# A change to a kernel

A Trainium2 kernel in Tile. Each change is traced through the code before it is run; then its result is given, and at the end why.

## The inputs

From the reference program:

~~~python
kernel_name = 'mk_conv_attn_hybrid_d2_conv_nhwc128_221a8e'
~~~

The reference program's inputs, by name, type and shape:

~~~text
x: float32 [4, 48, 48, 128]
L0_conv_in_proj_w: float32 [512, 128]
L0_conv_conv_w: float32 [256, 1, 3, 3]
L0_conv_conv_b: float32 [256]
L0_conv_x_proj_w: float32 [4, 40, 256]
L0_conv_dt_proj_w: float32 [4, 256, 8]
L0_conv_dt_proj_b: float32 [4, 256]
L0_conv_A_logs: float32 [1024, 16]
L0_conv_Ds: float32 [1024]
L0_conv_norm_g: float32 [256]
L0_conv_norm_b: float32 [256]
L0_conv_out_proj_w: float32 [128, 256]
L1_ffn_sigma: float32 [16]
L1_ffn_phi: float32 [4096, 16]
L1_ffn_M_u: float32 [4, 3, 128, 128]
L1_ffn_M_phi_plus: float32 [4, 16, 128, 128]
L1_ffn_M_phi_minus: float32 [4, 16, 128, 128]
L1_ffn_log_weights: float32 [4]
L1_ffn_gumbel: float32 [4]
~~~

## The kernel

This version passes the check below. Parts that the changes do not touch are left out, as marked.

~~~python
from collections import deque
from contextlib import ExitStack
import concourse.bass as bass
import concourse.tile as tile
from concourse import mybir
from concourse.masks import make_identity
from concourse._compat import with_exitstack
F32 = mybir.dt.float32
AF = mybir.ActivationFunctionType
ALU = mybir.AluOpType
AX = mybir.AxisListType
PSUM = bass.MemoryType.PSUM
DRAM = bass.MemoryType.DRAM
P = 128
B, H, W, C = 4, 48, 48, 128
L = H * W
NJ = L // 256
NT = L // P
D, NS, R, K = 256, 16, 8, 4
NH = D // P
CH = 384
NC = L // CH
NB = CH // P
RW = CH // W
KF = 16
NF = 4
LA = L // 2
SEGS = [(0, 144, 3), (144, 288, 2), (288, 576, 1), (576, 1152, 0)]
# ... lines 29 to 45 stand in the diff
    const = ctx.enter_context(tc.tile_pool(name="const", bufs=1))
    l0 = ctx.enter_context(tc.tile_pool(name="l0", bufs=1))
    st = ctx.enter_context(tc.tile_pool(name="st", bufs=1))
    dram = ctx.enter_context(tc.tile_pool(name="dram", bufs=1, space=DRAM))
    psum = ctx.enter_context(tc.tile_pool(name="psum", bufs=1, space=PSUM))
    nc.scalar.add_instruction(mybir.InstLoadActFuncSet(
        name=nc.get_next_instruction_name(), act_func_set_id=LN_EXP_SET))
    def bank(name):
        return psum.tile([P, 512], F32, tag="as", name=name, bufs=3)
    def scratch(name):
        return psum.tile([P, 512], F32, tag="da", name=name, bufs=3)
    ident = const.tile([P, P], F32, name="ident")
    make_identity(nc, ident)
    mhalf = const.tile([P, NT], F32, name="mhalf")
# ... lines 60 to 62 left out
    def transpose(dst, src, start=True, stop=True):
        n = src.shape[0]
        nc.tensor.matmul(dst, src, ident[:n, :n], is_transpose=True, start=start, stop=stop)
    def load(name, shape, src):
        t = const.tile(shape, F32, name=name)
        nc.sync.dma_start(t, src)
        return t
    win = load("win", [P, 2 * D], a["in_proj_wT"])
    cw = load("cw", [P, NH, 9], a["conv_w"].rearrange("(h p) t -> p h t", p=P))
    cb = load("cb", [P, NH], a["conv_b"].rearrange("(h p) -> p h", p=P))
    xw = load("xw", [P, NH, 2, P], a["x_proj_wT"].rearrange("(h p) q r -> p h q r", p=P))
    dtw = load("dtw", [P, 2, D], a["dt_proj"])
    A = load("A", [P, K, NH, NS], a["A_logs"].rearrange("(k h p) n -> p k h n", p=P, h=NH))
    Dk = load("Dk", [P, K, NH], a["Ds"].rearrange("(k h p) -> p k h", p=P, h=NH))
    ng = load("ng", [P, NH], a["norm_g"].rearrange("(h p) -> p h", p=P))
    nb = load("nb", [P, NH], a["norm_b"].rearrange("(h p) -> p h", p=P))
    ow = load("ow", [P, NH, C], a["out_proj_wT"].rearrange("(h p) c -> p h c", p=P))
    nc.scalar.activation(A, A, AF.Exp)
    nc.vector.tensor_scalar_mul(A, A, -1.0)
    dsum = const.tile([P, NH], F32, name="dsum")
# ... lines 83 to 88 stand in the diff
    nc.vector.memset(gmean, 0.25)
    nc.gpsimd.affine_select(gmean, gmean, pattern=[[-4, C // 4], [0, 4]], compare_op=ALU.is_ge,
                            fill=0.0, base=0, channel_multiplier=1)
    nc.gpsimd.affine_select(gmean, gmean, pattern=[[4, C // 4], [0, 4]], compare_op=ALU.is_ge,
                            fill=0.0, base=3, channel_multiplier=-1)
    gmean = gmean.rearrange("p g c -> p (g c)")
    carry = const.tile([P, NH, NS], F32, name="carry")
    xpad = [const.tile([P, RW + 2, W + 2], F32, name=f"xpad{i}") for i in range(2)]
# ... lines 97 to 103 stand in the diff
        v = t if k % 2 == 0 else t.rearrange("p h w -> p w h")
        return v[:, c * RW:(c + 1) * RW, :]
# ... lines 106 to 111 stand in the diff
    bT = [x[:, :nbt].rearrange("p (c j r n) -> p c j r n", c=NC, j=NB, r=2) for x in spare]
    duTs = [x[:, nbt + i * CH:nbt + (i + 1) * CH] for x in spare for i in range(4)]
    dAs = [st.tile([P, NJ, 2, C], F32, tag="t", name="dAs0").rearrange("p J f c -> p (J f c)"),
           st.tile([P, L + 2], F32, tag="xnT", name="dAs1"), st.tile([P, L], F32, tag="acc", name="dAs2")]
    dAs = [x[:, i * CH:(i + 1) * CH] for x in dAs for i in range(NC)]
    def take(ring):
        ring.append(ring.pop(0))
        return ring[-1]
    def on_pool(b, n, h):
        return (n, h) in (HEAD_C if b == 0 else BODY_C)
    def in_pairs(b, n):
        return n // 2 in PAIRS[b]
    def sigmoid(e, v):
# ... lines 125 to 151 stand in the diff
        nc.vector.tensor_tensor(g[:, 1:2], mv[:, 0:1], g[:, 0:1], ALU.subtract)
        nc.vector.scalar_tensor_tensor(g[:, 2:3], g[:, 1:2], g[:, 1:2], mv[:, 1:2], ALU.mult, ALU.add)
        ps = scratch(f"gv{b}")
# ... lines 155 to 163 stand in the diff
                nc.scalar.mul(dg[:, t], ident, cw[:, 0, t:t + 1])
        for c in range(NC):
# ... lines 166 to 184 stand in the diff
                else:
                    nc.vector.tensor_scalar(as3(v), windows[0], cw[:, h, 0:1], cb[:, h:h + 1], ALU.mult, ALU.add)
                    for t in range(1, 9):
                        nc.vector.scalar_tensor_tensor(as3(v), windows[t], cw[:, h, t:t + 1], as3(v),
                                                       ALU.mult, ALU.add)
                e = l0.tile([P, CH], F32, tag="e", bufs=2, name=f"se{b}_{h}_{c}")
                sigmoid(e, v)
                nc.gpsimd.tensor_tensor(xc[h][:, c * RW:(c + 1) * RW, :], as3(e), as3(v), ALU.mult)
                yield
# ... lines 194 to 197 left out
                for _ in prep(b, 0, 0, firsts[b]):
                    pass
            if b > 0 and c == 2:
                preparing = prep(b, 0, 0, firsts[b])
# ... lines 202 to 212 stand in the diff
                sigmoid(e, v)
                nc.vector.tensor_tensor(e, e, v, ALU.mult)
                nc.sync.dma_start(zs_d[:, h, c * CH:(c + 1) * CH], e)
                yield
    def x_proj(b, q, c):
        cs = slice(c * CH, (c + 1) * CH)
        ps = scratch(f"xp{b}_{q}_{c}")
        for h in range(NH):
            nc.tensor.matmul(ps[:, :CH], xw[:, h, q, :], in_order(begun[b][0][h], q, c),
                             start=(h == 0), stop=(h == NH - 1))
        xd = l0.tile([P, CH], F32, tag="yt", bufs=3, name=f"xd{b}_{q}_{c}")
        nc.scalar.activation(xd, ps[:, :CH], AF.Identity, bias=ones)
        nc.sync.dma_start(xd_d[b][q][:, cs], xd)
        if b == 0:
            ps = scratch(f"bt{b}_{q}_{c}")
# ... lines 228 to 230 left out
    def prep(b, k, c, res):
        q, r0 = k % 2, 64 * (k // 2)
        cs = slice(c * CH, (c + 1) * CH)
        xr = l0.tile([P, CH], F32, tag="xr", bufs=2, name=f"xr{b}_{k}_{c}")[r0:r0 + R + 1]
        nc.sync.dma_start(xr, xd_d[b][q][r0:r0 + R + 1, cs])
        yield
        for h in range(NH):
# ... lines 238 to 247 left out
            nc.vector.scalar_tensor_tensor(w, u, 1.0, e, ALU.subtract, ALU.subtract)
            nc.vector.tensor_tensor(w, r, w, ALU.subtract)
            dt = l0.tile([P, CH], F32, tag=f"dt{h}", bufs=2, name=f"dt{b}_{k}_{c}_{h}")
            nc.scalar.activation(dt, u, AF.Ln)
            nc.gpsimd.tensor_tensor(dt, dt, w, ALU.add)
            du = l0.tile([P, CH], F32, tag=f"du{h}", bufs=2, name=f"du{b}_{k}_{c}_{h}")
            nc.gpsimd.tensor_tensor(as3(du), as3(dt), in_order(begun[b][0][h], k, c), ALU.mult)
            res[h] = dt, du, take(duTs) if b == 0 else None
            yield
        if b == 0:
            yield
            for h in range(NH):
                ps = scratch(f"dut{b}_{k}_{c}_{h}")
                for j in range(NB):
# ... lines 262 to 276 stand in the diff
        for j in range(NB):
            stats = l0.tile([P, NH, 6], F32, tag="est", bufs=2, name=f"est{b}_{c}_{j}")
            for h in range(NH):
                nc.vector.bn_stats(stats[:, h], pl[h][:, j * P:(j + 1) * P])
            nc.vector.bn_aggr(mv[:, j], stats)
        rs = l0.tile([P, NB], F32, tag="ers", bufs=2, name=f"ers{b}_{c}")
        nc.vector.tensor_scalar_add(rs, mv[:, :, 1], 1e-5)
        nc.gpsimd.tensor_tensor(rs, rs, mhalf[:, :NB], ALU.pow)
        yield
        zs = [l0.tile([P, CH], F32, tag="e", bufs=2, name=f"zr{b}_{c}_{h}") for h in range(NH)]
        yg = []
        for h in range(NH):
            nc.sync.dma_start(zs[h], zs_d[:, h, cs])
            for j in range(NB):
                js = slice(j * P, (j + 1) * P)
                nc.vector.tensor_scalar(pl[h][:, js], pl[h][:, js], mv[:, j, 0:1], rs[:, j:j + 1],
                                        ALU.subtract, ALU.mult)
            ps = scratch(f"eb{b}_{c}_{h}")
            for j in range(NB):
                transpose(ps[:, j * P:(j + 1) * P], pl[h][:, j * P:(j + 1) * P])
            g = l0.tile([P, CH], F32, tag="u", bufs=2, name=f"yg{b}_{c}_{h}")
            nc.scalar.activation(g, ps[:, :CH], AF.Identity, scale=ng[:, h:h + 1], bias=nb[:, h:h + 1])
            nc.gpsimd.tensor_tensor(g, g, zs[h], ALU.mult)
            yg.append(g)
            yield
        ps = scratch(f"eo{b}_{c}")
        for j in range(NB):
            for h in range(NH):
                nc.tensor.matmul(ps[:, j * C:(j + 1) * C], yg[h][:, j * P:(j + 1) * P], ow[:, h, :],
                                 start=(h == 0), stop=(h == NH - 1))
        xf = xt.rearrange("p j c -> p (j c)")
        nc.vector.tensor_tensor(xf, xf, ps[:, :NB * C], ALU.add)
        nc.sync.dma_start(t_d[b].rearrange("(j p) c -> p j c", p=P)[:, rows], xt)
        yield
    ORDER = [(k, c) for k in (0, 1, 3, 2) for c in (range(NC) if k < 2 else reversed(range(NC)))]
    def unit(b, k, c, n, h, dt, du, duT, bB, bC, dB):
        name = f"{b}_{k}_{c}_{n}_{h}"
        rev = k >= 2
        first, last = (NC - 1, 0) if rev else (0, NC - 1)
# ... lines 316 to 326 left out
        nc.scalar.activation(dA, dt, AF.Exp, scale=A[:, k, h, n:n + 1])
# ... lines 328 to 342 left out
    def layer0():
        side, ahead = deque(), deque()
        def step(queue):
            while queue:
                try:
                    next(queue[0])
                    return
                except StopIteration:
                    queue.popleft()
        def finish(queue):
            while queue:
                step(queue)
        waiting, ends, side_y = [], [], [None] * NH
        def add_up(keep):
            while len(waiting) > keep:
                s, y, h, start, stop, more = waiting.pop(0)
                for j in range(NB):
                    transpose(y[:, j * P:(j + 1) * P], s[:, j * P:(j + 1) * P], start and j == 0,
# ... lines 361 to 387 stand in the diff
            next(start0)
# ... lines 389 to 403 stand in the diff
                                x_proj(b, 1, j)
                        if n == PREP:
                            preparing = prep(b, *ORDER[i + 1], ready)
                        if n >= PREP and n % 2 == 0:
                            next(preparing, None)
                        if n == NS // 2 and i + 2 == len(ORDER) and 0 < b < B - 1:
                            ahead.append(prologue(b + 1))
                    src = xd_d[b][q].rearrange("(r s n) l -> r s n l", r=2, s=4)[rev, 2:, n, c * CH:(c + 1) * CH]
                    bB = dB = None
                    if b == 0 and n in HEAD_PE:
                        dB = st.tile([P, NB, P], F32, tag="U", bufs=5, name=f"dB{b}_{k}_{c}_{n}")
                        for j in range(NB):
                            nc.scalar.mul(dB[:, j], ident, bT[q][:, c, j, rev, n:n + 1])
# ... lines 417 to 423 stand in the diff
                        pair = in_pairs(b, n)
                        if pair and n % 2 == 0:
                            held[h] = s
                            continue
                        if pair:
                            nc.gpsimd.tensor_tensor(held[h], held[h], s, ALU.add)
# ... lines 430 to 442 stand in the diff
            finish(ahead)
            done[0] = b + 1
            if b == 0:
                for _ in prologue(1):
                    yield 0.002
    def weights():
        sm = lambda n, w: st.tile([P, w], F32, tag=f"w_{n}", name=n)
# ... lines 450 to 454 left out
        nc.vector.tensor_scalar(lg, lg, m[:, 0:1], None, ALU.subtract)
# ... lines 456 to 462 left out
        for i in range(NF):
            nc.vector.tensor_tensor(hard[:, i:i + 1], hard[:, i:i + 1], m[:, 1:2], ALU.mult)
            nc.vector.tensor_tensor(m[:, 1:2], m[:, 1:2], hard[:, i:i + 1], ALU.subtract)
        nc.vector.tensor_sub(wts, hard, lg)
        nc.vector.tensor_add(wts, wts, lg)
        sg, quarter = sm("sg", KF), sm("quarter", KF)
        nc.sync.dma_start(sg, a["sigma"].partition_broadcast(P))
        nc.vector.memset(quarter, 0.25)
        nc.gpsimd.tensor_tensor(sg, sg, quarter, ALU.pow)
        ws = st.tile([P, KF, NF], F32, tag="w_ws", name="ws")
        for i in range(NF):
            nc.vector.tensor_scalar_mul(ws[:, :, i], sg, wts[:, i:i + 1])
# ... lines 475 to 499 stand in the diff
            for i in range(1, NF):
                nc.vector.scalar_tensor_tensor(dst[:, i], src[:, i], w[:, i:i + 1], dst[:, i - 1],
                                               ALU.mult, ALU.add)
        for k in range(KF):
            mp, ms = (st.tile([P, TT], F32, tag="tt", bufs=4, name=f"{x}{k}")[:, :2 * NF * C].rearrange(
# ... lines 505 to 507 left out
            nc.gpsimd.tensor_tensor(ms[:, 0], mp[:, 0], mp[:, 1], ALU.add)
            nc.gpsimd.tensor_tensor(ms[:, 1], mp[:, 0], mp[:, 1], ALU.subtract)
            G = st.tile([P, 2, NF, C], F32, tag="G", bufs=2, name=f"Gw{k}")
            for q in range(2):
                mix(G[:, q], ms[:, q], ws[:, k])
            nc.sync.dma_start(G_d[k], G)
            yield
        for j in range(3):
            mu = st.tile([P, TT], F32, tag="tt", bufs=4, name=f"mu{j}")[:, :NF * C].rearrange("p (i e) -> p i e", i=NF)
            nc.sync.dma_start(mu, a["M_u"][:, j].rearrange("i d e -> d i e"))
            G = st.tile([P, 2, NF, C], F32, tag="G", bufs=2, name=f"Gu{j}")
# ... lines 519 to 522 left out
    GT = 2 * GJ
    def norm_tokens(name, src, dst, g):
        s3, d3 = (t.rearrange("p J f c -> p (J f) c")[:, g * GT:(g + 1) * GT] for t in (src, dst))
        stats = st.tile([P, GT, 6], F32, tag="ln_st", bufs=2, name=f"{name}_st{g}")
# ... lines 527 to 535 left out
    def begin1(b, g):
        if b not in norms:
            norms[b] = (st.tile([P, NJ, 2, C], F32, tag="t", name=f"t{b}"),
                        st.tile([P, NJ, 2, C], F32, tag="xn", bufs=2, name=f"xn{b}"),
                        st.tile([P, L + 2], F32, tag="xnT", name=f"xnT{b}"))
        t, xn, xnT = norms[b]
# ... lines 542 to 553 left out
    def attention(b, t, xn, xnT):
        xn, tf = (x.rearrange("p J f c -> p (J f) c") for x in (xn, t))
        sums = st.tile([P, NT, NC + 1], F32, tag="sums", name=f"sums{b}")
        oT = st.tile([P, L], F32, tag="acc", name=f"oT{b}")
        for c in range(NC):
# ... lines 559 to 561 left out
            for m in range(NT + 1):
# ... lines 563 to 565 left out
                    p = st.tile([P, CH], F32, tag="U", bufs=5, name=f"p{b}_{c}_{m}")
# ... lines 567 to 570 left out
                yield 1.28
            nc.scalar.copy(oT[:, cs], po[:, :CH])
        nc.vector.tensor_reduce(sums[:, :, NC:], sums[:, :, :NC], AX.X, ALU.add)
        nc.vector.reciprocal(sums[:, :, NC], sums[:, :, NC])
        for c in range(NC):
            ps = bank(f"otr{b}_{c}")
            for j in range(NB):
                transpose(ps[:, j * P:(j + 1) * P], oT[:, (c * NB + j) * P:(c * NB + j + 1) * P])
            for j in range(NB):
                m = c * NB + j
                nc.vector.scalar_tensor_tensor(tf[:, m], ps[:, j * P:(j + 1) * P], sums[:, m, NC:], tf[:, m],
                                               ALU.mult, ALU.add)
            yield 0.32
# ... lines 584 to 657 stand in the diff
        uT = st.tile([P, L + 2], F32, tag="xnT", name=f"uT{b}").rearrange("p (f a) -> p f a", f=2)
        nc.vector.memset(uT[:, :, 0:1], 0.0)
        for g in range(NJ // GJ):
            norm_tokens(f"u{b}", t, u, g)
            for J in range(g * GJ, (g + 1) * GJ):
                ps = bank(f"utr{b}_{J}")
                for f in range(2):
                    transpose(ps[:, f * P:(f + 1) * P], u[:, J, f, :])
                nc.scalar.copy(uT[:, :, 1 + J * P:1 + (J + 1) * P], ps[:, :256].rearrange("c (f p) -> c f p", f=2))
            yield 0.64
        acc = st.tile([P, 2, LA], F32, tag="acc", name=f"acc{b}")
        Gu = [st.tile([P, 2, NF, C], F32, tag="G", bufs=2, name=f"Gu{b}_{i}") for i in range(2)]
        nc.sync.dma_start(Gu[0], Gu_d[:, 0:2])
        nc.sync.dma_start(Gu[1][:, 0], Gu_d[:, 2])
        for f in range(2):
            for c in range(LA // CH):
                c0 = c * CH
                ps = bank(f"ar{b}_{f}_{c}")
                for j in range(NB):
                    transpose(ps[:, j * P:(j + 1) * P], t[:, c * NB + j, f, :], start=(j == 0), stop=False)
                for lo, hi, s in segments(c0, c0 + CH):
                    for j in range(3):
                        g, back = (f + j) % 2, (j + 1 - f) // 2
                        nc.tensor.matmul(ps[:, lo - c0:hi - c0], Gu[j // 2][:, j % 2, s, :],
                                         uT[:, g, 1 + lo - back:1 + hi - back], start=False,
# ... lines 683 to 727 stand in the diff
                            yield 10.0
# ... lines 729 to 762 stand in the diff
            while done[0] <= b:
                yield None
            if b not in norms:
                for g in range(NJ // GJ):
                    for _ in begin1(b, g):
                        yield b
            t, xn, xnT = norms[b]
            w = 0.0
            for i, x in enumerate(attention(b, t, xn, xnT)):
# ... lines 772 to 774 left out
                yield b + w / T1
# ... lines 776 to 792 left out
    for _ in second:
        pass
def kernel(**inputs):
# ... lines 796 to 799 left out
    l0, l1 = "L0_conv_", "L1_ffn_"
# ... lines 801 to 809 left out
    phi = np.zeros((KF, 2, LA + P), np.float32)
# ... lines 811 to 841 left out
~~~

## The check

Each version is built for the chip and then run in the instruction-level simulator with its race detector on. The run must end, and the outputs must be finite and agree with the reference within bounds. A version can fail by a data race, a semaphore race, a deadlock, NaN or inf, wrong values, a read of memory that it has not written, or a refusal by the build. The simulator fills memory that was never written with NaN and refuses most reads of bytes that still belong to an earlier tile. Tile gives a tile its slot at its first write; tiles of one tag take their slots in the order in which the code first writes them, while other ready work may be reordered; a deadlock over slots is found when the kernel is built.

## Change 1, to the kernel above

~~~diff
--- before.py
+++ after.py
@@ -29,17 +29,23 @@
 LN_EXP_SET = 6
 SHIFT = -64.0
 RATE = 0.7
-TT = LA + 1
-SB = 12
+NCB = 5
+NEAR = 2 * CH + 1
+FAR = 2 * NCB * (P + 1)
+TT = FAR + CH + 1
+SB = 10
 HEAD_PE = {n for n in range(NS) if n % 8 not in (0, 3, 6)}
 HEAD_C = {(n, 1) for n in range(NS) if n % 8 != 7}
 BODY_C = set()
 PAIRS = [set(), set(), {0, 2, 4, 6}, {0, 2, 4, 6}]
 FAST = {(3, k) for k in range(0, KF, 2)} | {(2, k) for k in range(10, KF, 2)}
-AHEAD = 3
+AHEAD = 6
 TAPS_PE = 2
+ZSTEP = 16
+YBACK = 10
 PREP = 2
-LAG = 9
+NBC = 5
+LAG = 7
 @with_exitstack
 def hybrid_kernel(ctx: ExitStack, tc: tile.TileContext, a: dict, out: bass.AP):
     nc = tc.nc
@@ -83,6 +89,9 @@
     nc.vector.tensor_add(dsum, Dk[:, 0], Dk[:, 1])
     nc.vector.tensor_add(dsum, dsum, Dk[:, 2])
     nc.vector.tensor_add(dsum, dsum, Dk[:, 3])
+    skip = const.tile([P, NH, P], F32, name="skip")
+    for h in range(NH):
+        nc.vector.tensor_scalar_mul(skip[:, h], ident, dsum[:, h:h + 1])
     ones = const.tile([P, 1], F32, name="ones")
     nc.vector.tensor_add(ones, ident[:, R:R + 1], ident[:, 64 + R:65 + R])
     gmean = const.tile([P, C // 4, 4], F32, name="gmean")
@@ -97,7 +106,8 @@
     for t in xpad:
         nc.vector.memset(t, 0.0)
     t_d = [dram.tile([L, C], F32, name=f"t{b}") for b in range(B)]
-    comb_d = dram.tile([KF * 2, 12, 2 * P], F32, name="comb_d")
+    comb_d = dram.tile([KF * 2, 3 * NCB, 2 * P], F32, name="comb_d")
+    y_d = [dram.tile([L, D], F32, name=f"y{i}_d") for i in range(3)]
     G_d = dram.tile([KF, P, 2, NF, C], F32, name="G_d")
     Gu_d = dram.tile([P, 3, NF, C], F32, name="Gu_d")
     def in_order(t, k, c):
@@ -106,6 +116,7 @@
     def as3(t):
         return t.rearrange("p (r w) -> p r w", w=W)
     begun, firsts, xd_d, done, norms = {}, {}, {}, [0], {}
+    later = deque()
     spare = [st.tile([P, NJ, 2, C], F32, tag="xn", bufs=2, name=f"spare{q}").rearrange("p J f c -> p (J f c)")
              for q in range(2)]
     nbt = NC * NB * 2 * NS
@@ -125,27 +136,33 @@
         nc.scalar.activation(e, v, AF.Exp, scale=-1.0)
         nc.scalar.activation(e, e, AF.Ln, bias=1.0)
         nc.scalar.activation(e, e, AF.Exp, scale=-1.0)
+    def x_columns(b, lo, hi, space, name):
+        n = (hi - lo) * W
+        J = 3 if n == CH else 4
+        xt = l0.tile([P, 4, C], F32, tag="xt", bufs=2, name=f"x{name}{b}_{lo}")[:n // J, :J]
+        nc.sync.dma_start(xt, a["x"][b, lo * W:hi * W].rearrange("(j p) c -> p j c", p=n // J))
+        ps = space(f"xtr{name}{b}_{lo}")
+        for j in range(J):
+            transpose(ps[:, j * n // J:(j + 1) * n // J], xt[:, j])
+        return ps[:, :n]
+    def x_normed(b, g, *rows):
+        ps = x_columns(b, *rows)
+        x = l0.tile([P, (RW + 2) * W], F32, tag="xn", bufs=2, name=f"xn{rows[-1]}{b}_{rows[0]}")[:, :ps.shape[1]]
+        nc.scalar.activation(x, ps, AF.Identity, scale=g[:, 3:4], bias=g[:, 4:5])
+        return x
     def prologue(b):
         zs_d = dram.tile([P, NH, L], F32, tag="zs", bufs=2, name=f"zs{b}")
         xc = [l0.tile([P, H, W], F32, tag=f"xc{h}", name=f"xc{b}_{h}") for h in range(NH)]
         begun[b] = xc, zs_d
         firsts[b] = {}
         xd_d[b] = [dram.tile([P, L], F32, tag=f"xd{q}", bufs=2, name=f"xd{b}_{q}") for q in range(2)]
-        xT = l0.tile([P, L], F32, tag="xT", name=f"xT{b}")
-        src = a["x"][b].rearrange("(j p) c -> p j c", p=P)
         stats = l0.tile([P, NC, 6], F32, tag="gst", name=f"gst{b}")
         for c in range(NC):
-            xt = l0.tile([P, NB, C], F32, tag="xt", bufs=2, name=f"xt{b}_{c}")
-            nc.sync.dma_start(xt, src[:, c * NB:(c + 1) * NB])
-            ps = scratch(f"xtr{b}_{c}")
-            for j in range(NB):
-                transpose(ps[:, j * P:(j + 1) * P], xt[:, j])
-            nc.scalar.copy(xT[:, c * CH:(c + 1) * CH], ps[:, :CH])
-            nc.vector.bn_stats(stats[:, c], xT[:, c * CH:(c + 1) * CH])
+            nc.vector.bn_stats(stats[:, c], x_columns(b, c * RW, (c + 1) * RW, scratch, "s"))
             yield
         mv = l0.tile([P, 2], F32, tag="gmv", name=f"gmv{b}")
         nc.vector.bn_aggr(mv, stats)
-        g = l0.tile([P, 4], F32, tag="gg", name=f"gg{b}")
+        g = l0.tile([P, 5], F32, tag="gg", name=f"gg{b}")
         ps = scratch(f"gm{b}")
         nc.tensor.matmul(ps[:, 0:1], gmean, mv[:, 0:1], start=True, stop=True)
         nc.vector.tensor_copy(g[:, 0:1], ps[:, 0:1])
@@ -155,9 +172,9 @@
         nc.tensor.matmul(ps[:, 0:1], gmean, g[:, 2:3], start=True, stop=True)
         nc.vector.tensor_scalar_add(g[:, 3:4], ps[:, 0:1], 1e-5)
         nc.gpsimd.tensor_tensor(g[:, 3:4], g[:, 3:4], mhalf[:, 0:1], ALU.pow)
-        nc.vector.tensor_scalar(xT, xT, g[:, 0:1], g[:, 3:4], ALU.subtract, ALU.mult)
+        nc.vector.tensor_scalar(g[:, 4:5], g[:, 0:1], g[:, 3:4], -1.0, ALU.mult, ALU.mult)
         yield
-        dg = None
+        dg, space = None, scratch if b else bank
         if b == 0:
             dg = st.tile([P, TT], F32, tag="tt", bufs=4, name="dg")[:, :9 * P].rearrange("p (t c) -> p t c", t=9)
             for t in range(9):
@@ -166,19 +183,21 @@
             for h in range(NH):
                 xp = xpad[h]
                 lo, hi = max(0, c * RW - 1), min(H, (c + 1) * RW + 1)
+                if h == 0:
+                    x = x_normed(b, g, lo, hi, space, "w")
                 if c == 0:
                     nc.vector.memset(xp[:, 0:1, :], 0.0)
                 if c == NC - 1:
                     nc.vector.memset(xp[:, RW + 1:RW + 2, :], 0.0)
-                ps = scratch(f"ip{b}_{h}_{c}")
+                ps = space(f"ip{b}_{h}_{c}")
                 n = (hi - lo) * W
-                nc.tensor.matmul(ps[:, :n], win[:, h * P:(h + 1) * P], xT[:, lo * W:hi * W], start=True, stop=True)
+                nc.tensor.matmul(ps[:, :n], win[:, h * P:(h + 1) * P], x, start=True, stop=True)
                 r = lo - (c * RW - 1)
                 nc.scalar.copy(xp[:, r:r + hi - lo, 1:W + 1], as3(ps[:, :n]))
                 v = l0.tile([P, CH], F32, tag="w", bufs=3, name=f"v{b}_{h}_{c}")
                 windows = [xp[:, t // 3:t // 3 + RW, t % 3:t % 3 + W] for t in range(9)]
                 if dg is not None and h == 0 and c >= TAPS_PE:
-                    ps = scratch(f"cv{b}_{h}_{c}")
+                    ps = space(f"cv{b}_{h}_{c}")
                     for t in range(9):
                         nc.tensor.matmul(ps[:, :CH], dg[:, t], windows[t], start=(t == 0), stop=(t == 8))
                     nc.scalar.activation(v, ps[:, :CH], AF.Identity, bias=cb[:, h:h + 1])
@@ -202,11 +221,13 @@
             if b > 0 and c >= 2:
                 next(preparing, None)
         x_proj(b, 0, NC - 1)
-        for h in range(NH):
-            for c in range(NC):
+        later.append(gate(b, g, zs_d))
+    def gate(b, g, zs_d):
+        for c in range(NC):
+            x = x_normed(b, g, c * RW, (c + 1) * RW, scratch, "z")
+            for h in range(NH):
                 ps = scratch(f"z{b}_{h}_{c}")
-                nc.tensor.matmul(ps[:, :CH], win[:, D + h * P:D + (h + 1) * P], xT[:, c * CH:(c + 1) * CH],
-                                 start=True, stop=True)
+                nc.tensor.matmul(ps[:, :CH], win[:, D + h * P:D + (h + 1) * P], x, start=True, stop=True)
                 v = l0.tile([P, CH], F32, tag="w", bufs=3, name=f"zv{b}_{h}_{c}")
                 nc.scalar.copy(v, ps[:, :CH])
                 e = l0.tile([P, CH], F32, tag="e", bufs=2, name=f"ze{b}_{h}_{c}")
@@ -262,15 +283,23 @@
                     transpose(ps[:, j * P:(j + 1) * P], res[h][1][:, j * P:(j + 1) * P])
                 nc.scalar.copy(res[h][2], ps[:, :CH])
                 yield
-    def epilogue(b, c, y, zs_d):
+    def y_rows(i, c, h):
+        return y_d[i].rearrange("(j p) (h d) -> p h j d", p=P, h=NH)[:, h, c * NB:(c + 1) * NB]
+    def y_back(b, i, c):
+        yr = [l0.tile([P, CH], F32, tag="yr", bufs=4, name=f"yr{b}_{i}_{c}_{h}") for h in range(NH)]
+        for h in range(NH):
+            nc.sync.dma_start(yr[h].rearrange("p (j d) -> p j d", j=NB), y_rows(i, c, h))
+        return yr
+    def epilogue(b, c, y, others, zs_d):
         cs = slice(c * CH, (c + 1) * CH)
         rows = slice(c * NB, (c + 1) * NB)
-        xt = l0.tile([P, NB, C], F32, tag="xt", bufs=2, name=f"xr{b}_{c}")
+        xt = l0.tile([P, NB, C], F32, tag="xe", name=f"xr{b}_{c}")
         nc.sync.dma_start(xt, a["x"][b].rearrange("(j p) c -> p j c", p=P)[:, rows])
         pl = []
         for h in range(NH):
             yl = l0.tile([P, CH], F32, tag="yt", bufs=3, name=f"yl{b}_{c}_{h}")
-            nc.scalar.copy(yl, y[h][:, :CH])
+            nc.vector.tensor_tensor(yl, y[h][:, :CH], others[0][h], ALU.add)
+            nc.gpsimd.tensor_tensor(yl, yl, others[1][h], ALU.add)
             pl.append(yl)
         yield
         mv = l0.tile([P, NB, 2], F32, tag="emv", bufs=2, name=f"emv{b}_{c}")
@@ -361,27 +390,30 @@
                               stop and j == NB - 1)
                 if start and more is not None:
                     for j in range(NB):
-                        transpose(y[:, j * P:(j + 1) * P], more[:, j * P:(j + 1) * P], False, False)
+                        nc.tensor.matmul(y[:, j * P:(j + 1) * P], more[:, j * P:(j + 1) * P], skip[:, h],
+                                         start=False, stop=False)
                 if stop:
                     ends.pop(0)(h)
-        def end_of(b, k, c, y, ya, xc):
+        def end_of(b, k, c, y, others):
             def end(h):
                 if k == ORDER[-1][0]:
                     side_y[h] = y[h]
                     if h == NH - 1:
-                        side.append(epilogue(b, c, list(side_y), begun[b][1]))
+                        side.append(epilogue(b, c, list(side_y), others, begun[b][1]))
                     return
                 yt = l0.tile([P, CH], F32, tag="yt", bufs=3, name=f"yt{b}_{k}_{c}_{h}")
-                nc.scalar.copy(yt, y[h][:, :CH])
-                ps = scratch(f"yb{b}_{k}_{c}_{h}")
-                for j in range(NB):
-                    transpose(ps[:, j * P:(j + 1) * P], yt[:, j * P:(j + 1) * P])
-                v = in_order(ya[h], k, c)
-                if k == ORDER[0][0]:
-                    nc.vector.scalar_tensor_tensor(v, in_order(xc[h], k, c), dsum[:, h:h + 1], as3(ps[:, :CH]),
-                                                   ALU.mult, ALU.add)
-                else:
-                    nc.vector.tensor_tensor(v, v, as3(ps[:, :CH]), ALU.add)
+                if k < 2:
+                    nc.scalar.copy(yt, y[h][:, :CH])
+                    nc.sync.dma_start(y_rows(k, c, h), yt.rearrange("p (j d) -> p j d", j=NB))
+                    return
+                nc.vector.tensor_tensor(yt, y[h][:, :CH], others[0][h], ALU.add)
+                by_column = y_d[2].rearrange("(r w) (h d) -> w r h d", w=W, h=NH)
+                for i in range(RW):
+                    for j in range(NB):
+                        lo, hi = max(i * H, j * P), min((i + 1) * H, (j + 1) * P)
+                        if lo < hi:
+                            nc.sync.dma_start(by_column[c * RW + i, lo - i * H:hi - i * H, h],
+                                              yt[lo - j * P:hi - j * P, j * P:(j + 1) * P])
             return end
         start0 = prologue(0)
         for _ in range(NC + 1 + AHEAD * NH):
@@ -389,15 +421,17 @@
         ahead.append(start0)
         for b in range(B):
             xc = begun[b][0]
-            ya = [l0.tile([P, H, W], F32, tag=f"ya{h}", name=f"ya{b}_{h}") for h in range(NH)]
             ready = None
             for i, (k, c) in enumerate(ORDER):
                 now, ready, preparing = firsts[b] if i == 0 else ready, {}, None
                 q, rev = k % 2, k // 2
                 y = [psum.tile([P, 512], F32, tag=f"y{h}", name=f"y{b}_{k}_{c}_{h}") for h in range(NH)]
-                ends.extend([end_of(b, k, c, y, ya, xc)] * NH)
+                others = []
+                ends.extend([end_of(b, k, c, y, others)] * NH)
                 held = {}
                 for n in range(NS):
+                    if n == YBACK and k >= 2:
+                        others.extend(y_back(b, x, c) for x in ((1,) if k == 3 else (0, 2)))
                     if i + 1 < len(ORDER):
                         if n == 0 and ORDER[i + 1] == (1, 0):
                             for j in range(NC):
@@ -417,7 +451,7 @@
                     else:
                         bB = l0.tile([P, CH], F32, tag="bB", bufs=3, name=f"bB{b}_{k}_{c}_{n}")
                         nc.sync.dma_start(bB, src[0].partition_broadcast(P))
-                    bC = l0.tile([P, CH], F32, tag="bC", bufs=6, name=f"bC{b}_{k}_{c}_{n}")
+                    bC = l0.tile([P, CH], F32, tag="bC", bufs=NBC, name=f"bC{b}_{k}_{c}_{n}")
                     nc.sync.dma_start(bC, src[1].partition_broadcast(P))
                     for h in range(NH):
                         s = unit(b, k, c, n, h, *now[h], bB, bC, dB)
@@ -430,13 +464,15 @@
                             s = held[h]
                         more = None
                         if k == ORDER[-1][0]:
-                            more = ya[h].rearrange("p h w -> p (h w)")[:, c * CH:(c + 1) * CH]
+                            more = xc[h].rearrange("p h w -> p (h w)")[:, c * CH:(c + 1) * CH]
                         waiting.append((s, y[h], h, n == 0 or (pair and n == 1), n == NS - 1, more))
                         add_up(LAG)
                     step(side)
                     step(ahead)
                     if n % 2 or b == 0:
                         step(ahead)
+                    if n % ZSTEP == ZSTEP - 1:
+                        step(later)
                     yield 1.0 / (NS * len(ORDER))
             add_up(0)
             finish(side)
@@ -475,25 +511,32 @@
         ph = st.tile([P, TT], F32, tag="tt", bufs=4, name="ph")[:2 * KF, :LA]
         nc.sync.dma_start(ph, a["phi"].rearrange("k q l -> (k q) l")[:, :LA])
         lag = lambda m: ph[:, LA - P * (m + 1):LA - P * (m - 1)]
-        both = st.tile([P, TT], F32, tag="tt", bufs=4, name="both")[:2 * KF, :3 * 2 * P].rearrange(
-            "p (j c) -> p j c", j=3)
+        both = st.tile([P, TT], F32, tag="tt", bufs=4, name="both")[:2 * KF, :6 * 2 * P].rearrange(
+            "p (j c) -> p j c", j=6)
         nc.vector.tensor_copy(both[:, 0], lag(3))
         nc.vector.tensor_tensor(both[:, 0, :P], both[:, 0, :P], ph[:, LA - P:], ALU.add)
         for i in (1, 2):
             nc.vector.tensor_tensor(both[:, i], lag(i), lag(3 + i), ALU.add)
+        v, w, m = (both[:, i] for i in range(3, 6))
+        stt = nc.vector.scalar_tensor_tensor
         for i in range(3):
-            comb = st.tile([P, TT], F32, tag="tt", bufs=4, name=f"comb{i}")[:2 * KF, :6 * P].rearrange(
-                "p (j c) -> p j c", j=3)
+            comb = st.tile([P, TT], F32, tag="tt", bufs=4, name=f"comb{i}")[:2 * KF, :NCB * 2 * P].rearrange(
+                "p (j c) -> p j c", j=NCB)
             if i < 2:
-                at = {d: lag(3 * i + 3 + d) for d in range(-2, 3)}
+                d = [lag(3 * i + 1 + x) for x in range(5)]
             else:
-                at = {-2: lag(1), -1: lag(2), 0: both[:, 0], 1: both[:, 1], 2: both[:, 2]}
-            for j, (x, y, z) in enumerate(((2, 1, 0), (0, -1, 1), (-2, -1, 0))):
-                nc.vector.tensor_tensor(comb[:, j], at[x], at[y], ALU.subtract)
-                nc.vector.tensor_tensor(comb[:, j], comb[:, j], at[z], ALU.subtract)
-            nc.sync.dma_start(comb_d[:, 3 * i:3 * i + 3], comb)
-        nc.sync.dma_start(comb_d[:, 9], lag(2))
-        nc.sync.dma_start(comb_d[:, 10:12], both[:, :2])
+                d = [lag(1), lag(2), both[:, 0], both[:, 1], both[:, 2]]
+            nc.vector.tensor_tensor(v, d[1], d[3], ALU.subtract)
+            nc.vector.tensor_tensor(w, d[2], d[3], ALU.subtract)
+            stt(m, v, -0.5, d[0], ALU.mult, ALU.add)
+            nc.vector.tensor_tensor(comb[:, 0], m, d[2], ALU.subtract)
+            stt(comb[:, 1], w, 0.5, d[1], ALU.mult, ALU.add)
+            nc.vector.tensor_scalar_mul(m, v, -1.0 / 3.0)
+            stt(comb[:, 2], w, 0.5, m, ALU.mult, ALU.add)
+            nc.vector.tensor_scalar_mul(comb[:, 3], v, -1.0 / 6.0)
+            stt(m, v, 2.0, d[4], ALU.mult, ALU.add)
+            nc.vector.tensor_tensor(comb[:, 4], m, d[2], ALU.subtract)
+            nc.sync.dma_start(comb_d[:, NCB * i:NCB * (i + 1)], comb)
         yield
         def mix(dst, src, w):
             nc.vector.tensor_scalar_mul(dst[:, 0], src[:, 0], w[:, 0:1])
@@ -584,74 +627,77 @@
     def segments(lo, hi):
         return [(max(lo, x), min(hi, y), s) for x, y, s in SEGS if x < hi and y > lo]
     def taps(t, lo, hi):
-        return t[:, LA - 1 - lo:(LA - 1 - hi if hi < LA else None):-1]
-    def conv(ps, u, tt, g, back, c0):
-        nb_ = (c0 + CH) // P
-        for J in range(nb_):
+        return t[:, TT - 2 - lo:TT - 2 - hi:-1] if hi < TT - 1 else t[:, TT - 2 - lo::-1]
+    def comb(t, i, back):
+        i *= P + 1
+        return t[:, i + 127 + back:(i + back - 1 if i + back else None):-1]
+    def near(ps, u, t, g, back, J0, c, start, stop):
+        c0, last = c * CH, (c + 1) * NB - 1
+        for J in range(J0, last + 1):
             lo = max(c0, J * P)
-            nc.tensor.matmul(ps[:, lo - c0:CH], u[:, J, g, :], taps(tt, lo - J * P - back, c0 + CH - J * P - back),
-                             start=(J == 0), stop=(J == nb_ - 1))
-    cts, xs, sums_at = [], [], []
+            nc.tensor.matmul(ps[:, lo - c0:CH], u[:, J, g, :], taps(t, lo - J * P - back, c0 + CH - J * P - back),
+                             start=start and J == J0, stop=stop and J == last)
+    def ends(ps, u0, u2, t, i, back, start, stop):
+        nc.tensor.matmul(ps[:, :P], u2, comb(t, i, back), start=start, stop=False)
+        nc.tensor.matmul(ps[:, 2 * P:CH], u0, comb(t, i + 4, back), start=False, stop=stop)
+    def middles(ps, us, t, i, back, start, stop):
+        for x in range(3):
+            nc.tensor.matmul(ps[:, x * P:(x + 1) * P], us[:, x], comb(t, i + 1 + x, back),
+                             start=start and x == 0, stop=stop and x == 2)
+    def u_sums(dst, u0, u1, u2):
+        nc.vector.tensor_tensor(dst[2], u0, u2, ALU.add)
+        nc.vector.tensor_tensor(dst[0], dst[2], u1, ALU.add)
+        nc.vector.tensor_tensor(dst[1], dst[2], u1, ALU.subtract)
+        nc.vector.scalar_tensor_tensor(dst[2], u1, 2.0, u2, ALU.mult, ALU.add)
+        nc.vector.scalar_tensor_tensor(dst[2], u0, 4.0, dst[2], ALU.mult, ALU.add)
+    ctx_tiles, vs_tiles = [], []
     def fast_tiles(b, u):
-        if not cts:
+        if not ctx_tiles:
             ring = [l0.tile([P, H, W], F32, tag=x, name=f"ring_{x}").rearrange("p h w -> p (h w)")
-                    for x in ("xc0", "xc1", "ya0", "ya1")]
-            ring.append(l0.tile([P, L], F32, tag="xT", name="ring_xT"))
-            cts.extend(x[:, :12 * (P + 1)].rearrange("p (i c) -> p i c", i=12) for x in ring[:4])
-            xs.extend(x[:, 12 * (P + 1):12 * (P + 1) + 512] for x in ring)
-            sums_at.append(ring[4])
-        us = sums_at[0][:, :2 * 2 * 3 * C].rearrange("p (x g i c) -> p x g i c", x=2, g=2, i=3)
-        pairs = ((1, 2), (0, 2), (0, 1))
-        for x in range(2):
-            for i, (p, q) in enumerate(pairs):
-                nc.vector.tensor_tensor(us[:, x, :, i], u[:, x * NB + p], u[:, x * NB + q], ALU.add)
-        vs = [[l0.tile([P, NB, C], F32, tag="bC", bufs=6, name=f"vs{b}_{x}_{g}") for g in range(2)] for x in range(2)]
+                    for x in ("xc0", "xc1")]
+            n = NCB * (P + 1)
+            ctx_tiles.extend(x[:, i * n:(i + 1) * n] for i in range(2) for x in ring)
+            vs_tiles.extend(x[:, 2 * n:2 * n + 6 * C].rearrange("p (i c) -> p i c", i=6) for x in ring)
         for g in range(2):
-            nc.vector.tensor_tensor(vs[0][g], u[:, :NB, g], u[:, NB:2 * NB, g], ALU.add)
-            for i, (p, q) in enumerate(pairs):
-                nc.vector.tensor_tensor(vs[1][g][:, i], vs[0][g][:, p], vs[0][g][:, q], ALU.add)
-        return us, vs
-    def conv_fast(name, u, sums, tt, ct, g, back):
-        us, vs = sums
-        back_ = lambda i: ct[:, i, 127 + back:(back - 1 if back else None):-1]
-        def below(ps, c, stop):
-            for i in range(NB):
-                nc.tensor.matmul(ps[:, i * P:CH], u[:, c * NB + i, g, :], taps(tt, -back, CH - i * P - back),
-                                 start=(i == 0), stop=stop and i == NB - 1)
-        def full(part, ps, new, blocks, sums, combs, single):
-            for i in range(3):
-                nc.tensor.matmul(ps[:, (2 - i) * P:(3 - i) * P], blocks[:, i], back_(combs + i),
-                                 start=new and i == 0, stop=i == 2)
+            v = vs_tiles[g]
+            nc.vector.tensor_tensor(v[:, :NB], u[:, :NB, g], u[:, NB:2 * NB, g], ALU.add)
+            u_sums([v[:, 3 + i] for i in range(3)], *(v[:, i] for i in range(3)))
+        return vs_tiles
+    def conv_fast(name, u, us, vs, tt, ctx, g, back):
+        def full(part, y, ps, whole, u0, u2, us, t, i):
+            ends(ps, u0, u2, t, i, back, not whole, True)
             px = scratch(f"c{part}x{name}")
-            for at, i, d in ((0, 0, -1), (2, 1, 0), (1, 2, 1)):
-                nc.tensor.matmul(px[:, at * P:(at + 1) * P], sums[:, i], single(d), start=(at == 0), stop=(at == 1))
-            x = take(xs)
-            nc.scalar.copy(x[:, P:P + CH], px[:, :CH])
-            nc.scalar.copy(x[:, :P], px[:, 2 * P:CH])
-            return x
-        def of_lag(mid):
-            return lambda d: taps(tt, (mid + d) * P - back, (mid + d + 1) * P - back)
-        y = [l0.tile([P, CH], F32, tag="s", bufs=SB, name=f"U{name}_{c}") for c in range(3)]
-        ps = bank(f"cb{name}")
-        x = full("b", ps, True, u[:, NB:2 * NB, g], us[:, 1, g], 0, of_lag(3))
+            middles(px, us, t, i, back, True, True)
+            m = l0.tile([P, CH], F32, tag="yr", bufs=4, name=f"m{part}{name}")
+            nc.scalar.copy(m, px[:, :CH])
+            m1, m2, m3 = (m[:, x * P:(x + 1) * P] for x in range(3))
+            y0, y1, y2 = (y[:, x * P:(x + 1) * P] for x in range(3))
+            pq = l0.tile([P, CH], F32, tag="yt", bufs=3, name=f"pq{part}{name}")
+            p, q = pq[:, :P], pq[:, P:2 * P]
+            nc.gpsimd.tensor_tensor(p, m1, m2, ALU.add)
+            nc.gpsimd.tensor_tensor(q, m1, m2, ALU.subtract)
+            nc.gpsimd.tensor_tensor(y0, p, m3, ALU.add)
+            nc.vector.scalar_tensor_tensor(y1, m3, 2.0, q, ALU.mult, ALU.add)
+            nc.vector.scalar_tensor_tensor(y2, m3, 4.0, p, ALU.mult, ALU.add)
+            if whole:
+                nc.vector.tensor_tensor(y, y, ps[:, :CH], ALU.add)
+            else:
+                y, ps = (v[:, :CH].rearrange("p (i c) -> p i c", i=3)[:, ::2] for v in (y, ps))
+                nc.vector.tensor_tensor(y, y, ps, ALU.add)
+        y = [l0.tile([P, CH], F32, tag="bC", bufs=NBC, name=f"U{name}_0")]
+        y += [l0.tile([P, CH], F32, tag="s", bufs=SB, name=f"U{name}_{c}") for c in (1, 2)]
         m = l0.tile([P, CH], F32, tag="bB", bufs=3, name=f"cm{name}")
-        nc.vector.tensor_tensor(m, ps[:, :CH], x[:, P:P + CH], ALU.add)
-        nc.gpsimd.tensor_tensor(m, m, x[:, :CH], ALU.add)
+        full("b", m, bank(f"cb{name}"), False, u[:, NB, g], u[:, 2 * NB - 1, g], us[1][g], tt, 0)
         ps = bank(f"cz{name}")
-        below(ps, 2, False)
-        x = full("z", ps, False, u[:, :NB, g], us[:, 0, g], 3, of_lag(6))
-        nc.vector.tensor_tensor(y[2], ps[:, :CH], x[:, P:P + CH], ALU.add)
-        nc.gpsimd.tensor_tensor(y[2], y[2], x[:, :CH], ALU.add)
+        near(ps, u, tt, g, back, 2 * NB, 2, True, False)
+        full("z", y[2], ps, True, u[:, 0, g], u[:, NB - 1, g], us[0][g], tt, NCB)
         nc.gpsimd.tensor_tensor(y[2], y[2], m, ALU.add)
         yield y
         ps = bank(f"ca{name}")
-        below(ps, 0, True)
+        near(ps, u, tt, g, back, 0, 0, True, True)
         nc.scalar.copy(y[0], ps[:, :CH])
-        ps = bank(f"cx{name}")
-        x = full("x", ps, True, vs[0][g], vs[1][g], 6, lambda d: back_(10 + d))
-        nc.vector.tensor_tensor(y[1], ps[:, :CH], x[:, P:P + CH], ALU.add)
-        nc.gpsimd.tensor_tensor(y[1], y[1], x[:, :CH], ALU.add)
-        nc.vector.tensor_tensor(y[1], y[1], m, ALU.subtract)
+        full("x", y[1], bank(f"cx{name}"), False, vs[g][:, 0], vs[g][:, 2], vs[g][:, 3:], ctx, 0)
+        nc.gpsimd.tensor_tensor(y[1], y[1], m, ALU.subtract)
         nc.vector.tensor_tensor(y[1], y[1], y[0], ALU.subtract)
     def stu(b, t):
         u = st.tile([P, NJ, 2, C], F32, tag="xn", bufs=2, name=f"u{b}")
@@ -683,45 +729,58 @@
                                          stop=(j == 2 and hi == c0 + CH))
                 nc.vector.tensor_copy(acc[:, f, c0:c0 + CH], ps[:, :CH])
                 yield 2.24
-        phi = a["phi"]
+        us = st.tile([P, 2, 2, 3, C], F32, tag="us", name=f"us{b}")
+        for x in range(2):
+            u_sums([us[:, x, :, i] for i in range(3)], *(u[:, x * NB + i] for i in range(3)))
+        us = [[us[:, x, g] for g in range(2)] for x in range(2)]
+        reg = st.tile([P, 2, CH], F32, tag="reg", name=f"reg{b}")
         late = []
-        sums = None
-        def load_filter(k):
+        def load_filter(k, columns):
             G = st.tile([P, 2, NF, C], F32, tag="G", bufs=2, name=f"G{b}_{k}")
             nc.sync.dma_start(G, G_d[k])
-            tt = [st.tile([P, TT], F32, tag="tt", bufs=4, name=f"tt{b}_{k}_{q}") for q in range(2)]
+            t = [st.tile([P, TT], F32, tag="tt", bufs=4, name=f"tt{b}_{k}_{q}") for q in range(2)]
             for q in range(2):
-                row = phi[k, q]
-                nc.sync.dma_start(tt[q], bass.AP(row.tensor, row.offset, [[1, P], [1, LA + 1]]))
-            return G, tt
+                row = a["phi"][k, q]
+                nc.sync.dma_start(t[q][:, TT - columns:],
+                                  bass.AP(row.tensor, row.offset + LA + 1 - columns, [[1, P], [1, columns]]))
+            return G, t
+        def load_combs(dst, k, q, i, n):
+            row = comb_d[2 * k + q, i]
+            nc.sync.dma_start(dst.rearrange("p (i c) -> p i c", i=n),
+                              bass.AP(row.tensor, row.offset, [[1, P], [2 * P, n], [1, P + 1]]))
         def project(name, f, c, terms):
-            c0 = c * CH
             ps = bank(f"pr{name}")
+            c0 = min(c, 2) * CH
             for lo, hi, s in segments(c0, c0 + CH):
                 for i, (G, U) in enumerate(terms):
                     nc.tensor.matmul(ps[:, lo - c0:hi - c0], G[:, s, :], U[:, lo - c0:hi - c0],
                                      start=(i == 0), stop=(i == len(terms) - 1))
-            o = acc[:, f, c0:c0 + CH]
-            nc.vector.tensor_tensor(o, o, ps[:, :CH], ALU.add)
+            o = acc[:, f, c0:c0 + CH] if c < 3 else reg[:, f]
+            if c == 3 and not in_reg[f]:
+                nc.vector.tensor_copy(o, ps[:, :CH])
+                in_reg[f] = True
+            else:
+                nc.vector.tensor_tensor(o, o, ps[:, :CH], ALU.add)
         def even_odd(f, q):
             return (f + q) % 2, 1 if (q == 1 and f == 0) else 0
         def finish():
             while late:
                 project(*late.pop(0))
+        vs, in_reg = None, [False, False]
         for k0 in range(0, KF, 2):
             if (b, k0) in FAST:
-                if sums is None:
-                    sums = fast_tiles(b, u)
+                if vs is None:
+                    vs = fast_tiles(b, u)
                 for k in (k0, k0 + 1):
-                    G, tt = load_filter(k)
-                    ct = [take(cts) for q in range(2)]
+                    G, t = load_filter(k, CH + 1)
+                    ctx = [take(ctx_tiles) for q in range(2)]
                     for q in range(2):
-                        row = comb_d[2 * k + q]
-                        nc.sync.dma_start(ct[q], bass.AP(row.tensor, row.offset, [[1, P], [2 * P, 12], [1, P + 1]]))
+                        load_combs(t[q][:, :FAR], k, q, 0, 2 * NCB)
+                        load_combs(ctx[q], k, q, 2 * NCB, NCB)
                     for f in range(2):
                         U = []
                         for q in range(2):
-                            for y in conv_fast(f"{b}_{k}_{f}_{q}", u, sums, tt[q], ct[q], *even_odd(f, q)):
+                            for y in conv_fast(f"{b}_{k}_{f}_{q}", u, us, vs, t[q], ctx[q], *even_odd(f, q)):
                                 yield 10.0
                                 finish()
                             U.append(y)
@@ -729,34 +788,54 @@
                         for c in range(LA // CH):
                             late.append((f"{b}_{k}_{f}_{c}", f, c, [(G[:, q], U[q][c]) for q in range(2)]))
                 continue
-            loaded = [load_filter(k) for k in (k0, k0 + 1)]
+            loaded = [load_filter(k, NEAR) for k in (k0, k0 + 1)]
+            for c, f in [(c, f) for c in range(2) for f in range(2)] + [(c, f) for f in range(2) for c in (2, 3)]:
+                if (c, f) == (2, 0):
+                    for k, (_, t) in zip((k0, k0 + 1), loaded):
+                        for q in range(2):
+                            load_combs(t[q][:, :FAR], k, q, 0, 2 * NCB)
+                terms = []
+                for k, (G, t) in zip((k0, k0 + 1), loaded):
+                    for q in range(2):
+                        g, back = even_odd(f, q)
+                        name = f"{b}_{k}_{f}_{q}_{c}"
+                        ps = bank(f"cv{name}")
+                        if c < 2:
+                            near(ps, u, t[q], g, back, 0, c, True, True)
+                        elif c == 2:
+                            near(ps, u, t[q], g, back, 2 * NB, 2, True, False)
+                            for x in range(2):
+                                ends(ps, u[:, x * NB, g], u[:, x * NB + 2, g], t[q], NCB * (1 - x), back, False, x == 1)
+                        else:
+                            for x in range(2):
+                                middles(ps, us[x][g], t[q], NCB * (1 - x), back, x == 0, x == 1)
+                        U = st.tile([P, CH], F32, tag="U", bufs=5, name=f"U{name}")
+                        nc.scalar.copy(U, ps[:, :CH])
+                        terms.append((G[:, q], U))
+                        finish()
+                        yield (1.28, 3.2, 2.2, 1.3)[c]
+                late.append((f"{b}_{k0}_{f}_{c}", f, c, terms))
+                yield 2.56
+        finish()
+        if in_reg[0]:
             for f in range(2):
-                for c in range(LA // CH):
-                    terms = []
-                    for k, (G, tt) in zip((k0, k0 + 1), loaded):
-                        for q in range(2):
-                            g, back = even_odd(f, q)
-                            name = f"{b}_{k}_{f}_{q}_{c}"
-                            ps = bank(f"cv{name}")
-                            U = st.tile([P, CH], F32, tag="U", bufs=5, name=f"U{name}")
-                            conv(ps, u, tt[q], g, back, c * CH)
-                            nc.scalar.copy(U, ps[:, :CH])
-                            terms.append((G[:, q], U))
-                            finish()
-                            yield (3 * c + 2) * 0.64
-                    late.append((f"{b}_{k0}_{f}_{c}", f, c, terms))
-                    yield 2.56
-        finish()
+                y = acc[:, f, 2 * CH:].rearrange("p (i c) -> p i c", i=3)
+                m1, m2, m3 = (reg[:, f, x * P:(x + 1) * P] for x in range(3))
+                nc.vector.tensor_tensor(y, y, m1.unsqueeze(1).to_broadcast([P, 3, P]), ALU.add)
+                nc.vector.tensor_tensor(y[:, ::2], y[:, ::2], m2.unsqueeze(1).to_broadcast([P, 2, P]), ALU.add)
+                nc.vector.tensor_tensor(y[:, 1], y[:, 1], m2, ALU.subtract)
+                for i, w in enumerate((1.0, 2.0, 4.0)):
+                    nc.vector.scalar_tensor_tensor(y[:, i], m3, w, y[:, i], ALU.mult, ALU.add)
         dst = out[b].rearrange("(J p f) c -> p J f c", p=P, f=2)
         for J in range(NJ):
             ps = bank(f"ot{b}_{J}")
             for f in range(2):
                 transpose(ps[:, f * P:(f + 1) * P], acc[:, f, J * P:(J + 1) * P])
-            o = st.tile([P, 2, C], F32, tag="o", bufs=2, name=f"o{b}_{J}")
-            nc.vector.tensor_copy(o.rearrange("p f c -> p (f c)"), ps[:, :256])
-            nc.sync.dma_start(dst[:, J], o)
+            o = st.tile([P, CH], F32, tag="U", bufs=5, name=f"o{b}_{J}")[:, :2 * C]
+            nc.vector.tensor_copy(o, ps[:, :2 * C])
+            nc.sync.dma_start(dst[:, J], o.rearrange("p (f c) -> p f c", f=2))
             yield 0.22
-    T1 = 889.0
+    T1 = 828.0
     def layer1():
         setup = weights()
         for b in range(B):
~~~

### Trace

1. Hunks in order.
- Constants: `TT` 1153 to 1675 (`FAR`=1290), `SB` 10, `AHEAD` 6, `LAG` 7, `NBC` 5.
- `skip` holds diag(dsum). `comb_d` gets 15 rows, and `y_d` adds three DRAM tiles.
- Prologue: `xT` goes; `x_columns` and `x_normed` reload x (tags `xt`, `xn`). The z half becomes `gate`, queued in `later`.
- Epilogue: tag `xe`, plus `others` from tag `yr`.
- `end_of`: sums pass through `y_d`; `ya` goes.
- `weights`: five combinations per filter part.
- Layer 1: `near`, `ends`, `middles`, `u_sums`, a new `conv_fast`, and tiles `us`, `reg`. Output tile `o` moves to tag `U`.

2. `x_columns` sizes. With RW=8, c=0 takes rows 0..9: n=432, J=4, 108 partitions, columns 108j. A middle c has n=480, J=4, 120 partitions. The stats and gate calls have n=384, J=3, 128 partitions. All stay within 512 columns, and `ident[:n, :n]` matches each source. GpSimd reads none of these banks. The new affine is x*g3 + g4 with g4 = g0*g3*(-1), equal to (x-mean)*rstd.

3. Is `g` (tag `gg`, one slot) still alive when `gate` uses it? `gate` has 6*2=12 yields and is stepped once per chunk at n=15. For b=0, `start0` runs 19 steps: 6 stats, 1, then 12 conv. The rest runs at n=0, so gate steps fall in chunks 0..11. The next prologue starts after b=0, or at chunk 22 for b=1 and 2. The epilogue first needs `zs_d` in k=2, chunk 18 onward. Both uses come after gate's last step. The `xn` and `xt` rings therefore do not mix gate(b) with prologue(b+1).

4. `y_d` traffic. y[h] holds [position, channel] blocks, so `y_rows(k, c, h)` as [p, j, d] matches yt. For k=3, `others[0]` is chunk c of `y_d[1]`, the same column order. The rewrite puts position i*48+r at row r, column c*8+i. For i=2, positions 96..143 split into j=0 (96..127, r 0..31) and j=1 (partitions 0..15, r 32..47). Source and target sizes agree, and all 8 columns are covered.

5. Can `y_back` be traced before its writer? The last chunk of the previous k ends after LAG=7 further entries. By n=10 the new chunk has pushed 20 entries, or 14 with pairs (2+4+2+4+2). Both exceed 7, so writes to `y_d[1]` (last k=1 chunk) and `y_d[2]` (last k=3 chunk) are traced first and the tile dependency orders the DMAs. `others` is filled at n=10, before `end` runs in the next chunk.

6. `yr` has 4 slots and k=2 takes 4 per chunk. The previous chunk's readers sit in `end`, or in the epilogue's first step near n=3 to 6, before the next n=10. `xe` has one slot; an epilogue has about 5 yields against 16 side steps, so it finishes before its successor begins.

7. Does y0's new tile block the epilogue? Odd LAG makes the new chunk's h=0 start trace before `step(side)` reads old y[0]. That read needs only the finished old sums, `others` and free `yt` slots, none fed by the blocked matmul. No cycle forms.

8. `skip`: lhsT=`more` [channel, position], rhs=diag gives dsum*x in [position, channel], added once, in k=2, whose order is natural. The old code added dsum once, in k=0. The value is the same.

9. Five-product algebra, v=d1-d3, w=d2-d3. y0 on u0: (d1+w/2)+(w/2-v/3)-4v/6 = d1+w-v = d2. y0 on u2: d1+w-v/2+d0-v/2-d2 = d0. y1 on u0: d1+v/3-8v/6 = d3; on u1: d1+w-v = d2. y2 on u0: d1+w-v/3-16v/6+d4+2v-d2 = d4; on u1: d1+v/3-8v/6 = d3. `u_sums` yields sum, alternating sum and 4u0+2u1+u2, in `middles` order.

10. Columns. Tap l sits at TT-2-l, holding row[p+LA-1-l]. For c=1 the largest lag is 767, at column TT-769, the first that NEAR=769 loads. After `load_combs`, `near` for c=2 needs lags to 383, column TT-385=1290=FAR, just outside the overwritten part. The overwrite follows every c<2 read. `comb` at i+back=0 stops at None; at 1 it stops at 0 and gives columns 1..128. The deepest phi read is LA+127 of LA+128. `lag(8)` starts at 0.

11. PSUM. In `ends` with start, columns 128..255 stay unwritten; `full` reads only `[:, ::2]`, blocks 0 and 2. In `middles`, start only on x=0 clears the bank's bits, so the other blocks overwrite and then accumulate, per the Trainium skill, PSUM page.

12. `reg`: `project` uses c0=768 for c=3, entirely in segment s=0. The first use copies, later ones add, and the end spreads m1, m2, m3 with the signs of step 9. For b=3 `in_reg` stays False and the branch is skipped.

13. Slots in layer 1. `U`: 4 pending plus 1 written before `finish()` makes 5. `s`: 4 pending plus new y[2] is 5 of 10; `bC` holds 2 pending of 5, and `finish()` precedes y[0]. `vs` ends at 1290+768=2058 of 2304. The xc slots are taken where FAST starts: about (163+5*84)/828=0.70 of a batch, against (163+5*92)/889=0.70 before. The driver lines are left out.

14. Space, bytes per partition: -27648 (ya, xT), +1024, +3840, +1536, +6144, -1536, -3072, +1024, +8352, +6144, +3072, -2048 = -3168. Use shrinks.

15. No fault found. The riskiest new access is the `y_d[2]` read in k=2, closed by `n == YBACK` falling after the 7-entry lag. Residual risk lies in the unseen driver lines. The forecast is a pass.

Verdict before the run: it passes the check (chance of passing: 80 in 100).

### Result

The version deadlocked.

~~~text
DeadlockException: Deadlock detected!
Tile yr1_0_0_0_27193 (needed by I-27195, InstDMACopy from kernel.py::291) is waiting for a slot of tag 'yr' of pool 'l0' (bufs=4); all of that tag's slots are held by yr1_0_1_0_26252, yr1_0_1_1_26253, yr1_2_1_0_26256, yr1_2_1_1_26257.
Tile xr1_0_27413 (needed by I-27414, InstDMACopy from kernel.py::297) is waiting for a slot of tag 'xe' of pool 'l0' (bufs=1); all of that tag's slots are held by xr1_1_26839.
Tile xw2_31_26778 (needed by I-26779, InstDMACopy from kernel.py::143) is waiting for a slot of tag 'xt' of pool 'l0' (bufs=2); all of that tag's slots are held by xw2_15_26556, xw2_23_26679.
Tile tt0_14_0_30861 (needed by I-30863, InstDMACopy from kernel.py::744) is waiting for a slot of tag 'tt' of pool 'st' (bufs=4); all of that tag's slots are held by tt0_12_0_28892, tt0_12_1_28893, tt0_13_0_28898, tt0_13_1_28899.
Tile G0_14_30859 (needed by I-30860, InstDMACopy from kernel.py::740) is waiting for a slot of tag 'G' of pool 'st' (bufs=2); all of that tag's slots are held by G0_12_28890, G0_13_28896.
Tile xc2_0_26176 (needed by I-26437, InstTensorTensor from kernel.py::211) is waiting for a slot of tag 'xc0' of pool 'l0' (bufs=1); all of that tag's slots are held by xc1_0_12654.
Tile xc2_1_26177 (needed by I-26456, InstTensorTensor from kernel.py::211) is waiting for a slot of tag 'xc1' of pool 'l0' (bufs=1); all of that tag's slots are held by xc1_1_12655.
Tile bC1_2_0_5_27008 (needed by I-27009, InstDMACopy from kernel.py::455) is waiting for a slot of tag 'bC' of pool 'l0' (bufs=5); all of that tag's slots are held by bC1_2_0_0_26602, bC1_2_0_1_26657, bC1_2_0_2_26741, bC1_2_0_3_26816, bC1_2_0_4_26918.
[cut]
~~~

## Trying a fix

The message shows `xc2_0` and `xc2_1` waiting for the single slots of `xc0` and `xc1`, held by `xc1_0` and `xc1_1`. The change set this off with `more = xc[h]`: batch 1 now reads `xc` in its last chunk, index 23, while `prologue(2)` starts at `n == NS // 2` of chunk 22. That chunk then gives it 12 steps: 6 statistics, 1 for `g`, 5 of convolution, which write `xc2`. The held writes keep `v`, `se` and likely `xd` tiles in tags `w`, `e` and `yt`, of which epilogue (1, 1) needs `yt` before the `skip` matmuls can free `xc1`. The `yr`, `xe`, `xt` and `bC` lines fit as consequences. The repair must trace both last `more` reads before step 8 of the prologue. A later start does so without a second 9216-byte slot per `xc` tag.

~~~diff
--- before.py
+++ after.py
@@ -441,6 +441,6 @@
                         if n >= PREP and n % 2 == 0:
                             next(preparing, None)
-                        if n == NS // 2 and i + 2 == len(ORDER) and 0 < b < B - 1:
-                            ahead.append(prologue(b + 1))
+                    if n == 2 and i + 1 == len(ORDER) and 0 < b < B - 1:
+                        ahead.append(prologue(b + 1))
                     src = xd_d[b][q].rearrange("(r s n) l -> r s n l", r=2, s=4)[rev, 2:, n, c * CH:(c + 1) * CH]
                     bB = dB = None
~~~

Started at n=2 of chunk 23, the prologue has 7 steps through n=6 and first writes `xc` at n=7. With `LAG` 7 the last `more` reads are traced by n=4 unpaired and n=6 paired, and the previous epilogue's first step by n=5. About 21 steps remain in the chunk and `finish(ahead)` takes any rest. Space is unchanged. The risk is a second slot cycle in the unprinted driver lines or in layer 1, which the first fault hid. Chance of passing: 77 in 100.

The patched version passed the check.

The run bears out that the start of `prologue(b + 1)` in chunk 22, together with the new read of `xc` in chunk 23, caused the deadlock; the patched version was not run on a chip. The `yt` link stays a likely one: the calls of `x_proj` inside the convolution loop are in left-out lines, and the printed part of the message has no `yt` line. An `xd` tile need not hold a slot for it: its first write waits on `xc2`, and a `yl` tile traced after it must wait its turn in the tag. The `skip` matmuls of chunk 23 need the `y0` and `y1` slots of chunk 22, which the first step of epilogue (1, 1) frees. Of `w`, `e` and `yt`, that step takes only `yt`, and whether chunk 23 needs `w` or `e` rests on left-out lines. The patch cures the fault for the check. It gives up the prologue's overlap with the second half of chunk 22 and with n=0 and n=1 of chunk 23, for b=1 and 2. The 21 steps named in the try are all those from n=2 to n=15; after the 7 through n=6, 14 remain. "The repair must trace both last `more` reads" is too strong: a second slot per `xc` tag, if it fits, would also break the cycle.

## Why change 1 failed

The check gives the first part of the rule: a tile gets its slot at its first write, in code order within a tag; where the tag has one slot, it gets it once the earlier tile's reads and writes are done. With one slot, a reader traced after that write must therefore need nothing that waits on the new tile. Before the change `more` read `ya`, which no prologue writes, so the early prologue could not wait on it.

On a chip. The build stops while the instructions are being ordered, so no program exists and nothing reaches a chip.

The trace in hindsight. Step 7 went wrong: "That read needs only the finished old sums, `others` and free `yt` slots, none fed by the blocked matmul." It assumed free `yt` slots without listing who takes them. `x_proj` allocates `tag="yt"` inside the next prologue and reads `begun[b][0]`, the `xc` tiles with one slot each.

Step 8 saw the `dsum` term move from k=0 to k=2 but checked only its value, not that `more` now reads `xc` there and keeps it live longer. Step 3 had chunk 22 as the prologue's start and applied it only to `gg`, `xn` and `xt`. By n=2 of chunk 23 the prologue has made nine convolution steps, all ahead of that chunk's first `more` read, which is at n=3 for b=1. In the patched version it has made none by then.

To carry over. When a late read moves to another tile, find the first write of the later tile that reuses its slot; with one slot that is the next tile of the tag. If that write is traced earlier than the read, follow what the late read needs, ring by ring, for tiles that wait on the new one.
